# Filler matmuls ahead of the per-edge query selection on TensorE in the attention phase

A Trainium2 kernel in raw Bass, reviewed for correctness before it was run.

## The reference

~~~python
import numpy as np
import jax
import jax.numpy as jnp
def _softmax(x, axis=-1):
    return jax.nn.softmax(x, axis=axis)
def _gelu(x):
    return jax.nn.gelu(x, approximate=True)
def _silu(x):
    return jax.nn.silu(x)
def _sigmoid(x):
    return jax.nn.sigmoid(x)
def _layernorm(x, axis=-1, eps=1e-05):
    m = jnp.mean(x, axis=axis, keepdims=True)
    v = jnp.var(x, axis=axis, keepdims=True)
    return (x - m) / jnp.sqrt(v + eps)
def _scatter_add(tgt, idx, src, axis=0):
    return tgt.at[idx].add(src)
def _segment_sum(src, seg, n):
    return jax.ops.segment_sum(src, seg, n)
kernel_name = 'mk_gnn_resnorm_d4_gnn_r32_f4661f'
def setup_inputs(seed: int=0):
    np.random.seed(seed)
    _w = jnp.asarray
    def _rec_inputs():
        import jax
        import jax.numpy as jnp
        _gk = jax.random.key(seed)
        x = -0.0003713 + 1 * jax.random.normal(jax.random.fold_in(_gk, 1), (3125, 128), jnp.float32)
        _s = jax.random.randint(jax.random.fold_in(_gk, 2), (25000,), 0, 3125, jnp.int32)
        _d = jax.random.randint(jax.random.fold_in(_gk, 3), (25000,), 0, 3125, jnp.int32)
        _loop = jnp.arange(3125, dtype=jnp.int32)
        src = jnp.concatenate([_s, _d, _loop])
        dst = jnp.concatenate([_d, _s, _loop])
        _o = jnp.argsort(dst, stable=True)
        src = src[_o]
        dst = dst[_o]
        edge_weight = 0.000452788 + 0.999756 * jax.random.normal(jax.random.fold_in(_gk, 13), (53125,), jnp.float32)
        return (x, src, dst, edge_weight)
    x, src, dst, edge_weight = _rec_inputs()
    def _L0_gnn_setup():
        import jax, jax.numpy as jnp
        import numpy as np
        EPS = 1e-05
        key = jax.random.key(seed)
        ks = jax.random.split(key, 6)
        N, E, C, L = (3125, 50000, 128, 4)
        x = jax.random.normal(ks[0], (N, C), dtype=jnp.float32)
        edge_index = jax.random.randint(ks[1], (2, E), 0, N, dtype=jnp.int64)
        Wl = jax.random.normal(ks[2], (L, C, C), dtype=jnp.float32) * (1.0 / np.sqrt(C))
        bl = jax.random.normal(ks[3], (L, C), dtype=jnp.float32) * 0.01
        Wr = jax.random.normal(ks[4], (L, C, C), dtype=jnp.float32) * (1.0 / np.sqrt(C))
        ln_w = jnp.ones((L, C), dtype=jnp.float32)
        ln_b = jnp.zeros((L, C), dtype=jnp.float32)
        return {'x': x, 'edge_index': edge_index, 'Wl': Wl, 'bl': bl, 'Wr': Wr, 'ln_w': ln_w, 'ln_b': ln_b}
    _L0_gnn_all = _L0_gnn_setup()
    _L0_gnn_in = {k: v for k, v in _L0_gnn_all.items() if k in ('Wl', 'bl', 'Wr', 'ln_w', 'ln_b')}
    del _L0_gnn_all
    def _L1_gnn_setup():
        import jax, jax.numpy as jnp
        import numpy as np
        N_NODES = 3125
        N_EDGES = 50000
        D_IN = 128
        D_OUT = 128
        key = jax.random.key(seed)
        k1, k2, k3, k4, k5 = jax.random.split(key, 5)
        x = jax.random.normal(k1, (N_NODES, D_IN), dtype=jnp.float32)
        edge_index = jax.random.randint(k2, (2, N_EDGES), 0, N_NODES, dtype=jnp.int64)
        edge_features = jax.random.normal(k3, (N_EDGES,), dtype=jnp.float32)
        bound = 1.0 / np.sqrt(D_IN)
        W = jax.random.uniform(k4, (D_OUT, D_IN), minval=-bound, maxval=bound, dtype=jnp.float32)
        b = jax.random.uniform(k5, (D_OUT,), minval=-bound, maxval=bound, dtype=jnp.float32)
        return {'x': x, 'edge_index': edge_index, 'edge_features': edge_features, 'W': W, 'b': b}
    _L1_gnn_all = _L1_gnn_setup()
    _L1_gnn_in = {k: v for k, v in _L1_gnn_all.items() if k in ('W', 'b')}
    del _L1_gnn_all
    def _L2_gnn_setup():
        import jax, jax.numpy as jnp
        import numpy as np
        N, E, DIM, H = (50000, 25000, 128, 8)
        HD = DIM // H
        EPS = 1e-05
        def _batch_norm(x, g, b):
            mean = jnp.mean(x, axis=0)
            var = jnp.mean((x - mean) ** 2, axis=0)
            return (x - mean) * jax.lax.rsqrt(var + EPS) * g + b
        key = jax.random.key(seed)
        ks = jax.random.split(key, 12)
        s = 1.0 / np.sqrt(DIM)
        inp = {'h': jax.random.normal(ks[0], (N, DIM), jnp.float32), 'src': jax.random.randint(ks[1], (E,), 0, N, jnp.int32), 'dst': jax.random.randint(ks[2], (E,), 0, N, jnp.int32), 'Wq': jax.random.normal(ks[3], (DIM, DIM), jnp.float32) * s, 'Wk': jax.random.normal(ks[4], (DIM, DIM), jnp.float32) * s, 'Wv': jax.random.normal(ks[5], (DIM, DIM), jnp.float32) * s, 'Wo': jax.random.normal(ks[6], (DIM, DIM), jnp.float32) * s, 'bo': jnp.zeros((DIM,), jnp.float32), 'bn1_g': jnp.ones((DIM,), jnp.float32), 'bn1_b': jnp.zeros((DIM,), jnp.float32), 'bn2_g': jnp.ones((DIM,), jnp.float32), 'bn2_b': jnp.zeros((DIM,), jnp.float32), 'W1': jax.random.normal(ks[7], (DIM, 2 * DIM), jnp.float32) * s, 'b1': jnp.zeros((2 * DIM,), jnp.float32), 'W2': jax.random.normal(ks[8], (2 * DIM, DIM), jnp.float32) * (1.0 / np.sqrt(2 * DIM)), 'b2': jnp.zeros((DIM,), jnp.float32)}
        return inp
    _L2_gnn_all = _L2_gnn_setup()
    _L2_gnn_in = {k: v for k, v in _L2_gnn_all.items() if k in ('Wq', 'Wk', 'Wv', 'Wo', 'bo', 'bn1_g', 'bn1_b', 'bn2_g', 'bn2_b', 'W1', 'b1', 'W2', 'b2')}
    del _L2_gnn_all
    def _L3_gnn_setup():
        import jax, jax.numpy as jnp
        import numpy as np
        N_NODES = 3125
        D_IN = 128
        D_OUT = 128
        N_EDGES = 50000
        key = jax.random.key(seed)
        k1, k2, k3, k4 = jax.random.split(key, 4)
        x = jax.random.normal(k1, (N_NODES, D_IN), dtype=jnp.float32)
        edges = jax.random.randint(k2, (2, N_EDGES), 0, N_NODES, dtype=jnp.int32)
        bound = 1.0 / np.sqrt(D_IN)
        W = jax.random.uniform(k3, (D_OUT, D_IN), minval=-bound, maxval=bound, dtype=jnp.float32)
        b = jax.random.uniform(k4, (D_OUT,), minval=-bound, maxval=bound, dtype=jnp.float32)
        return {'x': x, 'edges': edges, 'W': W, 'b': b}
    _L3_gnn_all = _L3_gnn_setup()
    _L3_gnn_in = {k: v for k, v in _L3_gnn_all.items() if k in ('W', 'b')}
    del _L3_gnn_all
    return {'x': x, 'src': src, 'dst': dst, 'edge_weight': edge_weight, 'L0_gnn_Wl': _L0_gnn_in['Wl'], 'L0_gnn_bl': _L0_gnn_in['bl'], 'L0_gnn_Wr': _L0_gnn_in['Wr'], 'L0_gnn_ln_w': _L0_gnn_in['ln_w'], 'L0_gnn_ln_b': _L0_gnn_in['ln_b'], 'L1_gnn_W': _L1_gnn_in['W'], 'L1_gnn_b': _L1_gnn_in['b'], 'L2_gnn_Wq': _L2_gnn_in['Wq'], 'L2_gnn_Wk': _L2_gnn_in['Wk'], 'L2_gnn_Wv': _L2_gnn_in['Wv'], 'L2_gnn_Wo': _L2_gnn_in['Wo'], 'L2_gnn_bo': _L2_gnn_in['bo'], 'L2_gnn_bn1_g': _L2_gnn_in['bn1_g'], 'L2_gnn_bn1_b': _L2_gnn_in['bn1_b'], 'L2_gnn_bn2_g': _L2_gnn_in['bn2_g'], 'L2_gnn_bn2_b': _L2_gnn_in['bn2_b'], 'L2_gnn_W1': _L2_gnn_in['W1'], 'L2_gnn_b1': _L2_gnn_in['b1'], 'L2_gnn_W2': _L2_gnn_in['W2'], 'L2_gnn_b2': _L2_gnn_in['b2'], 'L3_gnn_W': _L3_gnn_in['W'], 'L3_gnn_b': _L3_gnn_in['b']}
def reference(x, src, dst, edge_weight, L0_gnn_Wl, L0_gnn_bl, L0_gnn_Wr, L0_gnn_ln_w, L0_gnn_ln_b, L1_gnn_W, L1_gnn_b, L2_gnn_Wq, L2_gnn_Wk, L2_gnn_Wv, L2_gnn_Wo, L2_gnn_bo, L2_gnn_bn1_g, L2_gnn_bn1_b, L2_gnn_bn2_g, L2_gnn_bn2_b, L2_gnn_W1, L2_gnn_b1, L2_gnn_W2, L2_gnn_b2, L3_gnn_W, L3_gnn_b):
    import jax
    import jax.numpy as jnp
    def _L0_gnn_ref(x, edge_index, Wl, bl, Wr, ln_w, ln_b):
        import jax, jax.numpy as jnp
        import numpy as np
        EPS = 1e-05
        N = x.shape[0]
        src, dst = (edge_index[0], edge_index[1])
        deg = jax.ops.segment_sum(jnp.ones_like(dst, dtype=x.dtype), dst, num_segments=N)
        inv_deg = jnp.where(deg > 0, 1.0 / deg, 0.0)[:, None]
        for l in range(Wl.shape[0]):
            agg = jax.ops.segment_sum(x[src], dst, num_segments=N) * inv_deg
            h = agg @ Wl[l].T + bl[l] + x @ Wr[l].T
            mu = jnp.mean(h, axis=-1, keepdims=True)
            var = jnp.mean(jnp.square(h - mu), axis=-1, keepdims=True)
            h = (h - mu) * jax.lax.rsqrt(var + EPS) * ln_w[l] + ln_b[l]
            x = jax.nn.relu(h)
        return x
    def _L1_gnn_ref(x, edge_index, edge_features, W, b):
        import jax, jax.numpy as jnp
        import numpy as np
        N_NODES = 3125
        N_EDGES = 50000
        D_IN = 128
        D_OUT = 128
        src, dst = (edge_index[0], edge_index[1])
        n = x.shape[0]
        messages = x[src] @ W.T + b
        out = jax.ops.segment_sum(messages, dst, num_segments=n)
        counts = jax.ops.segment_sum(jnp.ones_like(dst, dtype=messages.dtype), dst, num_segments=n)
        counts = jnp.maximum(counts, 1.0)
        out = out / counts[:, None]
        return jax.nn.relu(out)
    def _L2_gnn_ref(h, src, dst, Wq, Wk, Wv, Wo, bo, bn1_g, bn1_b, bn2_g, bn2_b, W1, b1, W2, b2):
        import jax, jax.numpy as jnp
        import numpy as np
        N, E, DIM, H = (50000, 25000, 128, 8)
        HD = DIM // H
        EPS = 1e-05
        def _batch_norm(x, g, b):
            mean = jnp.mean(x, axis=0)
            var = jnp.mean((x - mean) ** 2, axis=0)
            return (x - mean) * jax.lax.rsqrt(var + EPS) * g + b
        n = h.shape[0]
        h_in1 = h
        hn = _batch_norm(h, bn1_g, bn1_b)
        Q = (hn @ Wq).reshape(n, H, HD)
        K = (hn @ Wk).reshape(n, H, HD)
        V = (hn @ Wv).reshape(n, H, HD)
        score = jnp.einsum('ehd,ehd->eh', K[src], Q[dst]) / np.sqrt(HD)
        score = jnp.clip(score, -5.0, 5.0)
        smax = jax.ops.segment_max(score, dst, num_segments=n)
        a = jnp.exp(score - smax[dst])
        asum = jax.ops.segment_sum(a, dst, num_segments=n)
        a = a / asum[dst]
        m = V[src] * a[:, :, None]
        wV = jax.ops.segment_sum(m, dst, num_segments=n).reshape(n, DIM)
        h2 = wV @ Wo + bo
        h2 = h_in1 + h2
        h_in2 = h2
        h3 = _batch_norm(h2, bn2_g, bn2_b)
        h3 = jax.nn.relu(h3 @ W1 + b1) @ W2 + b2
        return h_in2 + h3
    def _L3_gnn_ref(x, edges, W, b):
        import jax, jax.numpy as jnp
        import numpy as np
        N_NODES = 3125
        D_IN = 128
        D_OUT = 128
        N_EDGES = 50000
        num_nodes = x.shape[0]
        src, tgt = (edges[0], edges[1])
        aggregated = jax.ops.segment_sum(x[src], tgt, num_segments=num_nodes)
        counts = jax.ops.segment_sum(jnp.ones_like(tgt, dtype=x.dtype), tgt, num_segments=num_nodes)
        counts = jnp.maximum(counts, 1.0)
        combined = x + aggregated / counts[:, None]
        out = combined @ W.T + b
        return jax.nn.relu(out)
    edge_index = jnp.stack([src, dst])
    x = _layernorm(x + _L0_gnn_ref(x, edge_index, L0_gnn_Wl, L0_gnn_bl, L0_gnn_Wr, L0_gnn_ln_w, L0_gnn_ln_b), axis=-1)
    x = _layernorm(x + _L1_gnn_ref(x, edge_index, edge_weight, L1_gnn_W, L1_gnn_b), axis=-1)
    x = _layernorm(x + _L2_gnn_ref(x, src, dst, L2_gnn_Wq, L2_gnn_Wk, L2_gnn_Wv, L2_gnn_Wo, L2_gnn_bo, L2_gnn_bn1_g, L2_gnn_bn1_b, L2_gnn_bn2_g, L2_gnn_bn2_b, L2_gnn_W1, L2_gnn_b1, L2_gnn_W2, L2_gnn_b2), axis=-1)
    x = _layernorm(x + _L3_gnn_ref(x, edge_index, L3_gnn_W, L3_gnn_b), axis=-1)
    return x
_drawn_inputs = setup_inputs
def setup_inputs(seed=0):
    import zlib
    import numpy as np
    out = dict(_drawn_inputs(seed))
    spreads = {'L0_gnn_ln_w': (1.0, 0.2),
     'L0_gnn_ln_b': (0.0, 0.1),
     'L2_gnn_bo': (0.0, 0.1),
     'L2_gnn_bn1_g': (1.0, 0.2),
     'L2_gnn_bn1_b': (0.0, 0.1),
     'L2_gnn_bn2_g': (1.0, 0.2),
     'L2_gnn_bn2_b': (0.0, 0.1),
     'L2_gnn_b1': (0.0, 0.1),
     'L2_gnn_b2': (0.0, 0.1)}
    factors = {'L0_gnn_bl': 3.876}
    for name, (base, spread) in spreads.items():
        noise = np.random.default_rng([zlib.crc32(name.encode()), seed]).standard_normal(out[name].shape)
        drawn = base * np.exp(spread * noise) if base else spread * noise
        out[name] = jnp.asarray(drawn.astype(out[name].dtype))
    for name, factor in factors.items():
        out[name] = (out[name] * factor).astype(out[name].dtype)
    return out
~~~

## The kernel before

This version passed the check below.

Parts that the change does not touch are left out, as marked.

~~~python
import numpy as np
import concourse.bass as bass
from concourse import mybir
from contextlib import ExitStack, contextmanager
fp32, fp16, bf16, i32 = mybir.dt.float32, mybir.dt.float16, mybir.dt.bfloat16, mybir.dt.int32
ALU = mybir.AluOpType
ACT = mybir.ActivationFunctionType
AX = mybir.AxisListType
N, E, C = 3125, 53125, 128
HEADS, HD = 8, 16
TILE = 125
NT = N // TILE
LANES = 128
CH = -(-E // LANES)
CHP = CH + 24
ROWS, ROWG = 104, CH // 104
NO_NODE = 4000.0
WN = 5
NW = N // WN
WKEYS = WN * NT
WCODES = WN * N
WBLK = NW // TILE
BATCH = 4
NBATCH = -(-NW // BATCH)
OHR = 3
MAGIC = 12582912.0
FAR = 16777216.0
GWN = 25
GW = N // GWN
GKEYS = GWN * NT
SA = 13
GHALF = SA * GWN
BK = 5
GSTEPS = -(-CH // BK)
BLK = 500
NBLK = N // BLK
EPS = 1e-5
GRP = 4
NG = CH // GRP
VW = C + HEADS
# ... lines 41 to 48 left out
GTILES = [group_tiles(g) for g in range(NG)]
assert max(len(ts) for ts in GTILES) <= 2
FIRST_OF = [min(g for g in range(NG) if t in GTILES[g]) for t in range(NT)]
LAST_OF = [max(g for g in range(NG) if t in GTILES[g]) for t in range(NT)]
SPILL = 15
SPRAY = (slice(0, 112), slice(112, TILE))
ALPHA_LN = 4096.0
LN_BOUND = 11.4
# ... lines 57 to 80 left out
def build(nc, x, src, dst, Wl, bl, Wr, ln_w, ln_b, W1g, b1g, Wq, Wk, Wv, Wo, bo, bn1_g, bn1_b,
          bn2_g, bn2_b, W1, b1, W2, b2, W3g, b3g, out):
    ET = mybir.EngineType
    V, S, G, T = nc.vector, nc.scalar, nc.gpsimd, nc.tensor
    dram = lambda name, shape, dt: nc.dram_tensor(name, shape, dt, kind="Internal").ap()
# ... lines 86 to 95 left out
    with ctx:
        def sb(name, shape, dt, scope=ctx):
            return scope.enter_context(nc.sbuf_tensor(name, shape, dt))
        def sem(name):
            return ctx.enter_context(nc.semaphore(name))
        ps = [ctx.enter_context(nc.psum_tensor(f"bank{i}", [128, 512], fp32)) for i in range(8)]
# ... lines 102 to 134 left out
        with s1:
# ... lines 136 to 172 left out
            WT = t("WT", [128, 10, C], fp32)
# ... lines 174 to 204 left out
            FULL = (E - N3) // LANES
            REST = E - N3 - FULL * LANES
            CONSTS = 6
            SETUP_CONSTS = 10
# ... lines 209 to 215 left out
            with nc.Block() as block:
# ... lines 217 to 260 left out
                def _(pool):
                    iota = lambda o, pat, b, cm: G.iota(o, pattern=pat, base=b, channel_multiplier=cm,
                                                        allow_small_or_imprecise_dtypes=True)
                    iota(iota_f[:, :], [[1, 128]], 0, 0).then_inc(consts_ready, 1)
                    iota(iota_p[:, :], [[0, 1]], 0, 1).then_inc(consts_ready, 1)
# ... lines 266 to 287 left out
                def _(dve):
# ... lines 289 to 333 left out
                    st.run(V.tensor_reduce(out=absmax[0:TILE, 0:1], in_=xf[:, :, :], axis=AX.XY, op=ALU.max,
                                           apply_absolute_value=True))
                    V.tensor_copy(absmax[:, 1:2], absmax[:, 0:1]).then_inc(absmax_ready, 1)
                    def select(j):
# ... lines 338 to 358 left out
                    for l in range(3):
                        st.done(V.tensor_reduce(out=bound[:, l:l + 1], in_=lnw_all[:, l, :], axis=AX.X, op=ALU.max,
                                                apply_absolute_value=True))
                        st.done(V.tensor_reduce(out=bound[:, 4 + l:5 + l], in_=lnb_all[:, l, :], axis=AX.X, op=ALU.max,
                                                apply_absolute_value=True))
                    dve.wait_ge(sel_turned, WBLK)
                    decode(slice(split, NW), ps[7][:, 0:TILE], edge_ok[:, 7:8])
# ... lines 366 to 386 left out
                def _(pe):
                    pe.wait_ge(setup_step, SETUP_CONSTS)
                    T.matmul(ps[3][0:TILE, 0:8], zeros_h[0:1, 0:TILE], zeros_h[0:1, 0:8], start=True, stop=False, skip_group_check=True)
                    for g in range(ROWG):
                        pe.wait_ge(ended_ready, g + 1)
                        for j in range(WBLK):
                            last = T.matmul(ps[3][0:TILE, j:j + 1], ended[:, g, j * TILE:(j + 1) * TILE], ones_h[0:ROWS, 0:1],
                                            start=False, stop=(g == ROWG - 1), skip_group_check=True)
                    last.then_inc(chunk0_counted, 1)
                    pe.wait_ge(src_f, 1)
# ... lines 397 to 409 left out
                    pe.wait_ge(edge_ok_ready, 1)
                    T.matmul(ps[3][:, 8:10], ones[:, :], edge_ok[:, 4:6], start=True, stop=True, skip_group_check=True
                             ).then_inc(edge_ok_summed, 1)
        counts_all = sb("counts_all", [128, NT * N + 3], fp16)
        counts = counts_all[0:TILE, 0:NT * N].rearrange("p (s d) -> p s d", s=NT)
        s2 = ExitStack()
        with s2:
# ... lines 417 to 452 left out
            PER_BLK = BLK // (BATCH * WN)
            DEG_LAG = 3
# ... lines 455 to 459 left out
            with nc.Block() as block:
# ... lines 461 to 466 left out
                def _(pool):
                    G.iota(iota_k[:, :].rearrange("p (s d) -> p s d", d=GWN), pattern=[[1, NT], [NT, GWN]], base=0,
                           channel_multiplier=0, allow_small_or_imprecise_dtypes=True).then_inc(gen_consts, 1)
                    G.iota(win_off[:, :], pattern=[[-GKEYS, GW]], base=0, channel_multiplier=0,
                           allow_small_or_imprecise_dtypes=True).then_inc(gen_consts, 1)
                @block.vector
                def _(dve):
# ... lines 474 to 516 left out
                def _(pe):
# ... lines 518 to 526 left out
                    def window(w, slot):
                        a, b = banks(slot)
                        pe.wait_ge(window_free, w + 1)
                        for o in (a, b):
                            T.matmul(o, zeros[:, :], iota_k[:, 0:o.shape[1]], start=True, stop=False, skip_group_check=True)
                        with pe.Fori(0, GSTEPS) as i:
                            n = w * GSTEPS + i
                            for k in range(BK):
                                pe.wait_ge(pair_ready, n * BK + k + 2)
                                T.matmul(a, gen_sl[:, k, 0:TILE], gen_key[:, k, 0:GHALF], start=False, stop=False,
                                         skip_group_check=True)
                                T.matmul(b, gen_sl[:, k, 0:TILE], gen_key[:, k, GHALF:GKEYS], start=False,
                                         stop=False, skip_group_check=True).then_inc(pair_free, 1)
                        for o in (a, b):
                            last = T.matmul(o[:, 0:2], zeros[:, :], iota_k[:, 0:2], start=False, stop=True, skip_group_check=True)
                        last.then_inc(window_done, 1)
                    general = not_all_hit(ET.PE)
                    with pe.If(general <= 0):
                        for n in range(NBATCH):
# ... lines 546 to 548 left out
                            for i in range(in_batch(n)):
                                last = T.matmul(ps[n % 4][0:TILE, i * WKEYS:(i + 1) * WKEYS], oh_sl[n % OHR][:, :, i],
                                                oh_key[n % OHR][:, :, i], start=True, stop=True)
                            last.then_inc(batch_done, 1)
                            for b in degree_blocks_after(n):
# ... lines 554 to 597 left out
        PER = {
# ... lines 599 to 607 left out
        KINDS = ["sage", "sage", "sage", "sage_res", "message", "final"]
        PIN = [0, 1, 0, 1, 0, 1]
        W_AGG = [0, 1, 2, 3, 8, 9]
        W_SELF = [4, 5, 6, 7, None, 9]
        SEMS = {name: sem(name) for name in PER["sage"]}
        FROM_ONE = ("agg_scaled", "y_free", "y_done", "xt_copied", "out_done")
# ... lines 614 to 648 left out
        BIAS_STEPS = 9
# ... lines 650 to 665 left out
        def layers(ls):
            sl = ExitStack()
            with sl:
# ... lines 669 to 693 left out
                LOADS = {"sage": 5, "sage_res": 5, "message": 2, "final": 3}
                loaded = lambda l: 16 * sum(LOADS[KINDS[m]] for m in ls if m <= l)
                w_S = lambda name: SEMS[name]
                with nc.Block() as block:
                    @block.tensor
                    def _(pe):
# ... lines 700 to 721 left out
                        def project(l, b, nt, p):
# ... lines 723 to 725 left out
                            if own:
                                pe.wait_ge(bias_step, BIAS_STEPS * (ls.index(l) + 1))
                                T.matmul(y_ps[p][0:TILE, 0:nt * C], ones3[:, :],
                                         bias_rows[:, 0:nt, :].rearrange("p j c -> p (j c)"), start=True, stop=False, skip_group_check=True)
                                pe.wait_ge(w_S("xt_copied"), at("xt_copied", l, b, 1))
                            pe.wait_ge(w_S("agg_scaled"), at("agg_scaled", l, b, 1))
                            for j in range(nt):
                                y = y_ps[p][0:TILE, j * C:(j + 1) * C]
                                cols = slice(j * TILE, (j + 1) * TILE)
                                if own:
                                    T.matmul(y, xt_sb[:, cols], wt[:, 1, :], start=False, stop=False, skip_group_check=True)
                                last = T.matmul(y, agg_sb[:, cols], wt[:, 0, :], start=not own, stop=True, skip_group_check=own)
                            last.then_inc(w_S("y_done"), 1)
                        def turn_out(b, nt):
# ... lines 740 to 913 left out
                    def _(sp):
# ... lines 915 to 921 left out
                        for l in ls:
# ... lines 923 to 938 left out
                            if l == 0:
                                sp.wait_ge(deg_stored, 16)
                                sp.dma_start(has_edge[:, :], deg_d.rearrange("(t p) -> p t", p=TILE), allow_slow_non_contiguous=True
                                             ).then_inc(deg_cols, 16)
                                for rows in SPRAY:
# ... lines 944 to 969 left out
        Q = carve([TILE, NT + 1, C])
# ... lines 971 to 988 left out
        with s5:
            t = lambda name, shape, dt: sb(name, shape, dt, s5)
            RING = 4
            kv = carve([LANES, RING, GRP, 2 * C])
            prod = carve([LANES, GRP, C])
            VA = [carve([LANES, GRP, VW]) for _ in range(2)]
# ... lines 995 to 997 left out
            oh32 = [shared[:, :].rearrange("p (k n) -> p k n", k=GRP), t("oh32_1", [LANES, GRP, 2 * TILE], fp32)]
            iota_n = t("iota_n", [LANES, 2 * TILE], fp16)
            ident_h = t("ident_h", [LANES, LANES], fp16)
            idx = [t("idx0", [LANES, 2], i32)]
            score = [t(f"score{i}", [LANES, GRP * HEADS], fp32) for i in range(2)]
# ... lines 1003 to 1036 left out
            with s4:
# ... lines 1038 to 1052 left out
                with nc.Block() as block:
# ... lines 1054 to 1066 left out
                    def _(pool):
                        G.iota(iota_n[:, :], pattern=[[1, 2 * TILE]], base=0, channel_multiplier=0,
                               allow_small_or_imprecise_dtypes=True)
                        G.iota(win_start[:, :], pattern=[[-TILE, NT]], base=0, channel_multiplier=0,
                               allow_small_or_imprecise_dtypes=True)
                        pool.wait_ge(counts_saved, 32)
                        G.memset(acc[:, :, :], 0.0)
                        G.memset(oh32[1][:, :, :], 0.0)
                    @block.tensor
                    def _(pe):
                        pe.wait_ge(bn_in, 80)
                        for i, (b, d0, w, t0, nt) in enumerate(order):
# ... lines 1079 to 1081 left out
                            for j in range(nt):
# ... lines 1083 to 1087 left out
                                T.matmul(kv_ps[n % 3][0:TILE, 0:2 * C], hn, wkvq[:, 0:2, :].rearrange("p w c -> p (w c)"),
                                         start=True, stop=True)
                                T.matmul(ps[5 + n % 3][0:TILE, 0:C], hn, wkvq[:, 2, :], start=True, stop=True).then_inc(qkv_done, 1)
                    @block.vector
                    def _(dve):
# ... lines 1093 to 1102 left out
                        V.memset(Q[:, NT, :], 0.0)
                        V.tensor_copy(ident_h[:, :], ident[:, :])
                        dve.wait_ge(att_in, 48)
                        st = Steps(dve, acc_step)
                        st.run(V.tensor_scalar(qidx_f[:, :], dst_l[:, :], float(N - 1), None, ALU.min))
                        st.run(V.tensor_copy(qidx[:, :], qidx_f[:, :]))
                        for i, (b, d0, w, t0, nt) in enumerate(order):
                            for j in range(nt):
                                n = first_tile[i] + j
                                dve.wait_ge(qkv_done, n + 1)
                                V.tensor_scalar(Q[:, t0 + j, :], ps[5 + n % 3][0:TILE, 0:C], 1.0 / float(np.sqrt(HD)),
                                                None, ALU.mult).then_inc(q_copied, 1)
                    @block.scalar
                    def _(act):
                        act.wait_ge(bn_var, 1)
                        S.activation(bcol[:, 2:3], bmv[:, 1:2], ACT.Sqrt, bias=eps_t[:, 0:1]).then_inc(bn_std, 1)
                        act.wait_ge(bn_ready, 1)
                        def norm(i):
                            act.wait_ge(x2_turned, min(i, NBLK) + NBLK if i >= 2 else NBLK + 1)
                            if i >= 2:
                                act.wait_ge(qkv_done, first_tile[i - 1])
                            w = order[i][2]
                            S.activation(hn_T[i % 2][:, 0:w], ps[2 + i % 2][:, 0:w], ACT.Identity,
                                         scale=bcol[:, 4:5], bias=bcol[:, 5:6]).then_inc(hn_ready, 1)
                        norm(0)
                        for i, (b, d0, w, t0, nt) in enumerate(order):
                            if i < NBLK:
                                norm(i + 1)
                            if i >= 2:
                                act.wait_ge(kv_out_done[i % 2], 32 * (i // 2))
                            for j in range(nt):
                                n = first_tile[i] + j
                                act.wait_ge(qkv_done, n + 1)
                                S.copy(kv_out[i % 2][:, j, :], kv_ps[n % 3][0:TILE, 0:2 * C]).then_inc(kv_copied, 1)
            tile_ps = [ps[4 + i][0:TILE, 0:VW] for i in range(2)]
            a_ps = [ps[7][:, 32 * i:32 * i + 32].rearrange("p (k h) -> p k h", h=HEADS) for i in range(2)]
            def windows_spanned(engine):
                return load_registers(nc, engine, flags[0:1, 0:4], NT)[1]
            with nc.Block() as block:
                @block.sync
                def _(sp):
                    sp.dma_start(q_d.rearrange("(t p) c -> p t c", p=TILE), Q[:, 0:NT, :]).then_inc(q_out_done, 16)
                    sp.dma_start(wo[:, :], Wo).then_inc(cols_in, 16)
                    for i, col in ((0, bn2_g), (1, bn2_b), (7, bo), (8, b1[0:C]), (9, b1[C:2 * C]), (10, b2)):
                        sp.dma_start(bcol6[:, i:i + 1], column(col)).then_inc(cols_in, 16)
                    sp.wait_ge(cols_in, 16 * 7)
                    sp.wait_ge(q_out_done, 16)
                @block.gpsimd
                def _(pool):
                    wide = windows_spanned(ET.Pool)
                    def gather(out_rows, table_d, index, signal):
                        G.indirect_dma_start(out=out_rows, out_offset=None, in_=table_d,
                                             in_offset=bass.IndirectOffsetOnAxis(ap=index, axis=0)).then_inc(signal, 16)
                    with pool.If(wide <= 1):
                        for g in range(NG):
                            if g >= RING:
                                pool.wait_ge(va_ready, g - RING + 1)
                            for k in range(GRP):
                                c = g * GRP + k
                                gather(kv[:, g % RING, k, :], kv_d, srcidx[:, c:c + 1], kv_in[g % RING])
                    with pool.Else():
                        pool.wait_ge(oh_ready, 1)
                        pool.sem_inc(pool_waits, 1)
                        pool.wait_ge(q_out_done, 16)
                        pool.sem_inc(pool_waits, 1)
                        with pool.Fori(0, CH) as c:
                            pool.wait_ge(gen_added, c * NT + 1)
                            pool.sem_inc(pool_waits, 1)
                            G.tensor_copy(idx[0][:, 0:1], srcidx[:, bass.ds(c, 1)]).then_inc(gen_idx, 1)
                            G.tensor_copy(idx[0][:, 1:2], qidx[:, bass.ds(c, 1)]).then_inc(gen_idx, 1)
                            pool.wait_ge(gen_idx, c * 2 + 2)
                            pool.sem_inc(pool_waits, 1)
                            gather(kv[:, 0, 0, :], kv_d, idx[0][:, 0:1], gen_in)
                            gather(kv[:, 0, 1, 0:C], q_d, idx[0][:, 1:2], gen_in)
                @block.vector
                def _(dve):
                    wide = windows_spanned(ET.DVE)
                    iota_ps = ps[6][:, 0:2 * TILE]
                    sums_ps = [ps[6][:, 256 + 32 * i:288 + 32 * i] for i in range(2)]
                    V.tensor_copy(iota_ps, iota_n[:, :])
                    V.memset(ps[4][:, :], 0.0).then_inc(att_consts, 1)
                    dve.sem_inc(gen_added, 1)
                    dve.wait_ge(att_consts, 1)
                    def one_hots(n):
                        shape = [LANES, GRP, len(GTILES[n]) * TILE]
                        V.tensor_tensor(oh16[:, n % 4, :, 0:shape[2]], iota_ps[:, 0:shape[2]].unsqueeze(1).to_broadcast(shape),
                                        reldst[:, n * GRP:(n + 1) * GRP].unsqueeze(2).to_broadcast(shape),
                                        ALU.is_equal).then_inc(oh_ready, 1)
                    with dve.If(wide <= 1):
                        one_hots(0)
                        one_hots(1)
                        for g in range(NG):
                            r = g % RING
                            dve.wait_ge(kv_in[r], (g // RING + 1) * 16 * GRP)
                            dve.wait_ge(qe_done, g + 1)
                            if g:
                                dve.wait_ge(score_sum, g)
                            V.tensor_tensor(prod[:, :, :], kv[:, r, :, 0:C],
                                            ps[2 + g % 2][:, 0:GRP * C].rearrange("p (k c) -> p k c", k=GRP),
                                            ALU.mult).then_inc(prod_ready, 1)
                            dve.wait_ge(prod_ready, g + 1)
                            V.tensor_reduce(out=sums_ps[g % 2], in_=prod[:, :, :].rearrange("p k (h c) -> p (k h) c", h=HEADS),
                                            axis=AX.X, op=ALU.add).then_inc(score_sum, 1)
                            dve.wait_ge(score_sum, g + 1)
                            V.tensor_scalar(score[g % 2][:, :], sums_ps[g % 2], 5.0, -5.0, ALU.min, ALU.max).then_inc(score_ready, 1)
                            if g + 2 < NG:
                                one_hots(g + 2)
                            dve.wait_ge(a_ready, g + 1)
                            V.tensor_tensor(VA[g % 2][:, :, 0:C].rearrange("p k (h c) -> p k h c", h=HEADS),
                                            kv[:, r, :, C:2 * C].rearrange("p k (h c) -> p k h c", h=HEADS),
                                            a_ps[g % 2].unsqueeze(3).to_broadcast([LANES, GRP, HEADS, HD]),
                                            ALU.mult).then_inc(va_ready, 1)
                    with dve.Else():
                        dve.sem_inc(oh_ready, 1)
                        with dve.Fori(0, CH) as c:
                            dve.wait_ge(gen_in, (c + 1) * 32)
                            V.tensor_tensor(prod[:, 0, :], kv[:, 0, 0, 0:C], kv[:, 0, 1, 0:C], ALU.mult).then_inc(prod_ready, 1)
                            V.tensor_scalar(rel_all[:, :], win_start[:, :], dst_l[:, bass.ds(c, 1)], None, ALU.add)
                            dve.wait_ge(prod_ready, c + 1)
                            V.tensor_reduce(out=score[0][:, 0:HEADS], in_=prod[:, 0, :].rearrange("p (h c) -> p h c", h=HEADS),
                                            axis=AX.X, op=ALU.add).then_inc(score_sum, 1)
                            dve.wait_ge(score_sum, c + 1)
                            V.tensor_scalar(score[0][:, 0:HEADS], score[0][:, 0:HEADS], 5.0, -5.0, ALU.min, ALU.max).then_inc(gen_score, 1)
                            dve.wait_ge(gen_a, c + 1)
                            V.tensor_tensor(VA[0][:, 0, 0:C].rearrange("p (h c) -> p h c", h=HEADS),
                                            kv[:, 0, 0, C:2 * C].rearrange("p (h c) -> p h c", h=HEADS),
                                            VA[0][:, 0, C:VW].unsqueeze(2).to_broadcast([LANES, HEADS, HD]), ALU.mult)
                            with dve.Fori(0, NT) as w:
                                dve.wait_ge(gen_added, c * NT + w + 1)
                                V.tensor_scalar(oh32[0][:, 0, 0:TILE], iota_n[:, 0:TILE], rel_all[:, bass.ds(w, 1)], None,
                                                ALU.is_equal).then_inc(gen_oh, 1)
                                dve.wait_ge(gen_seg, c * NT + w + 1)
                                V.tensor_tensor(acc[:, bass.ds(w, 1), :], acc[:, bass.ds(w, 1), :],
                                                ps[4][0:TILE, 0:VW].unsqueeze(1), ALU.add).then_inc(gen_added, 1)
                @block.tensor
                def _(pe):
                    pe.wait_ge(att_consts, 1)
                    wide = windows_spanned(ET.PE)
                    def turn(n):
                        pe.wait_ge(oh_ready, n + 1)
                        if n >= 2:
                            pe.wait_ge(ohT_ready, n - 1)
                        bank = ps[n % 2][:, :].bitcast(fp16)
                        for w in range(len(GTILES[n])):
                            for k in range(GRP):
                                last = T.transpose(bank[0:TILE, (w * GRP + k) * LANES:(w * GRP + k + 1) * LANES],
                                                   oh16[:, n % 4, k, w * TILE:(w + 1) * TILE], ident_h[:, :])
                        last.then_inc(tr_done, 1)
                    def pick(n):
                        pe.wait_ge(ohT_ready, n + 1)
                        if n >= 2:
                            pe.wait_ge(prod_ready, n - 1)
                        nw = len(GTILES[n])
                        for k in range(GRP):
                            for w in range(nw):
                                last = T.matmul(ps[2 + n % 2][:, k * C:(k + 1) * C], ohT[n % 2][:, w, k, :], Q[:, GTILES[n][w], :],
                                                start=(w == 0), stop=(w == nw - 1))
                        last.then_inc(qe_done, 1)
                    def sums(n):
                        pe.wait_ge(va_ready, n + 1)
                        pe.wait_ge(oh32_ready, n + 1)
                        for w, tile in enumerate(GTILES[n]):
                            if tile >= 2 and n == FIRST_OF[tile]:
                                pe.wait_ge(tile_taken, tile - 1)
                            for k in range(GRP):
                                last = T.matmul(tile_ps[tile % 2], oh32[n % 2][:, k, w * TILE:(w + 1) * TILE], VA[n % 2][:, k, :],
                                                start=(n == FIRST_OF[tile] and k == 0), stop=(n == LAST_OF[tile] and k == GRP - 1))
                        last.then_inc(seg_done, 1)
                    with pe.If(wide <= 1):
                        for n in range(2):
                            turn(n)
                            pick(n)
                        for g in range(NG):
                            if g + 2 < NG:
                                turn(g + 2)
                            if g:
                                sums(g - 1)
                            if g + 2 < NG:
                                pick(g + 2)
                        sums(NG - 1)
                    with pe.Else():
                        with pe.Fori(0, CH) as c:
                            with pe.Fori(0, NT) as w:
                                pe.wait_ge(gen_oh, c * NT + w + 1)
                                T.matmul(ps[4][0:TILE, 0:VW], oh32[0][:, 0, 0:TILE], VA[0][:, 0, :], start=True,
                                         stop=True).then_inc(gen_seg, 1)
                @block.scalar
                def _(act):
                    wide = windows_spanned(ET.Activation)
                    def copy_turned(n):
                        act.wait_ge(tr_done, n + 1)
                        if n >= 2:
                            act.wait_ge(qe_done, n - 1)
                        nw = len(GTILES[n])
                        S.copy(ohT[n % 2][:, 0:nw, :, :].rearrange("p w k n -> p (w k n)"),
                               ps[n % 2][:, :].bitcast(fp16)[0:TILE, 0:nw * GRP * LANES]).then_inc(ohT_ready, 1)
                    def widen(n):
                        act.wait_ge(oh_ready, n + 1)
                        if n >= 2:
                            act.wait_ge(seg_done, n - 1)
                        w = len(GTILES[n]) * TILE
                        S.copy(oh32[n % 2][:, :, 0:w], oh16[:, n % 4, :, 0:w]).then_inc(oh32_ready, 1)
                    def take_tiles(n):
                        done = [tile for tile in range(NT) if LAST_OF[tile] == n]
                        for tile in done:
                            act.wait_ge(seg_done, n + 1)
                            S.copy(acc[:, tile, :], tile_ps[tile % 2]).then_inc(tile_taken, 1)
                    with act.If(wide <= 1):
                        copy_turned(0)
                        copy_turned(1)
                        widen(0)
                        for g in range(NG):
                            act.wait_ge(score_ready, g + 1)
                            if g >= 2:
                                act.wait_ge(seg_done, g - 1)
                            by_head = score[g % 2][:, :].rearrange("p (k h) -> p k h", h=HEADS)
                            S.activation(a_ps[g % 2], by_head, ACT.Exp)
                            S.activation(VA[g % 2][:, :, C:VW], by_head, ACT.Exp).then_inc(a_ready, 1)
                            if g + 2 < NG:
                                copy_turned(g + 2)
                            if g + 1 < NG:
                                widen(g + 1)
                            if g:
                                take_tiles(g - 1)
                        take_tiles(NG - 1)
                    with act.Else():
                        with act.Fori(0, CH) as c:
                            act.wait_ge(gen_score, c + 1)
                            S.activation(VA[0][:, 0, C:VW], score[0][:, 0:HEADS], ACT.Exp).then_inc(gen_a, 1)
        arena_at[0] = arena_mid
        s6 = ExitStack()
        with s6:
            t = lambda name, shape, dt: sb(name, shape, dt, s6)
            wvT = [carve([C, BLK]) for _ in range(2)]
            h2T = parts_all[0][:, :, :, :].rearrange("p t h c -> p (t h c)").bitcast(fp32)
            rden = carve([TILE, NT, HEADS])
            w1 = t("w1", [C, 2 * C], fp32)
            w2 = t("w2", [C, 2, C], fp32)
            hn = shared[:, 0:BLK]
            hid = [t(f"hid{i}", [C, 2, BLK], fp32) for i in range(2)]
            arena_at[0] = (NT - 1) * N + 16 - (NT - 1) * N % 16
            u = [carve([TILE, BLK // TILE, C]) for _ in range(2)]
            bst = t("bst6", [C, NBLK + 1, 6], fp32)
            bmv = t("bmv6", [C, 2], fp32)
            bcol = bcol6
            b2_added = sem("b2_added")
            stats = t("stats6", [TILE, 4, 6], fp32)
            mv = t("mv6", [TILE, 4, 2], fp32)
            std = t("std6", [TILE, 4], fp32)
            rstd = t("rstd6", [TILE, 4], fp32)
            ff_in = sem("ff_in")
            rden_step = sem("rden_step")
            wv_ready = sem("wv_ready")
            wvt_done = sem("wvt_done")
            wvt_copied = sem("wvt_copied")
            h2_done = sem("h2_done")
            h2_copied = sem("h2_copied")
            h2_stats = sem("h2_stats")
            bn2_step = sem("bn2_step")
            bn2_var = sem("bn2_var")
            bn2_std = sem("bn2_std")
            bn2_ready = sem("bn2_ready")
            hn2_ready = sem("hn2_ready")
            hid_done = sem("hid_done")
            hid_copied = sem("hid_copied")
            ff_done = sem("ff_done")
            u_ready = sem("u_ready")
            u_stats = sem("u_stats")
            u_std = sem("u_std")
            u_normed = sem("u_normed")
            hi_ready = sem("hi_ready")
            u_step = sem("u_step")
            with nc.Block() as block:
                @block.sync
                def _(sp):
                    sp.dma_start(w1[:, :], W1).then_inc(ff_in, 16)
                    sp.dma_start(w2[:, :, :], W2.rearrange("(j f) c -> f j c", j=2)).then_inc(ff_in, 16)
                    sp.wait_ge(h2_copied, NBLK + 1)
                    for rows in SPRAY:
                        sp.dma_start(counts_all[rows, SPILL * N:(NT - 1) * N],
                                     counts_d[rows, 0:(NT - 1 - SPILL) * N]).then_inc(counts_back, 16)
                @block.tensor
                def _(pe):
                    def turn(b, nt, t0):
                        pe.wait_ge(wv_ready, b + 1)
                        if b >= 2:
                            pe.wait_ge(wvt_copied, b - 1)
                        for j in range(nt):
                            last = T.transpose(ps[b % 2][:, j * TILE:(j + 1) * TILE], acc[:, t0 + j, 0:C], ident[0:TILE, 0:TILE])
                        last.then_inc(wvt_done, 1)
                    def hidden(b, w):
                        pe.wait_ge(hn2_ready, b + 1)
                        if b:
                            pe.wait_ge(hid_copied, b)
                        for j in range(2):
                            last = T.matmul(ps[4 + j][:, 0:w], w1[:, j * C:(j + 1) * C], hn[:, 0:w], start=True, stop=True)
                        last.then_inc(hid_done, 1)
                    every = list(blocks())
                    turn(0, 4, 0)
                    for b, d0, w, t0, nt in every:
                        if b < NBLK:
                            turn(b + 1, every[b + 1][4], every[b + 1][3])
                        pe.wait_ge(wvt_copied, b + 1)
                        if b >= 2:
                            pe.wait_ge(h2_copied, b - 1)
                        for j in range(nt):
                            o = ps[2 + b % 2][:, j * TILE:(j + 1) * TILE]
                            T.matmul(o, wo[:, :], wvT[b % 2][:, j * TILE:(j + 1) * TILE], start=True, stop=False)
                            for part in range(2):
                                last = T.matmul(o, x2[:, t0 + j, part, :], ident_a[0:TILE, 4, :], start=False, stop=(part == 1))
# ... lines 1413 to 1415 left out
                    for b, d0, w, t0, nt in every:
# ... lines 1417 to 1421 left out
                        for j in range(nt):
                            y = ps[6 + b % 2][0:TILE, j * C:(j + 1) * C]
                            cols = slice(j * TILE, (j + 1) * TILE)
                            T.matmul(y, hid[b % 2][:, 0, cols], w2[:, 0, :], start=True, stop=False)
                            T.matmul(y, hid[b % 2][:, 1, cols], w2[:, 1, :], start=False, stop=False)
                            last = T.matmul(y, h2T[:, d0 + j * TILE:d0 + (j + 1) * TILE], ident[:, :], start=False, stop=True)
                        last.then_inc(ff_done, 1)
                @block.scalar
# ... lines 1430 to 1526 left out
_INS = ["x", "src", "dst", "L0_gnn_Wl", "L0_gnn_bl", "L0_gnn_Wr", "L0_gnn_ln_w", "L0_gnn_ln_b", "L1_gnn_W", "L1_gnn_b",
        "L2_gnn_Wq", "L2_gnn_Wk", "L2_gnn_Wv", "L2_gnn_Wo", "L2_gnn_bo", "L2_gnn_bn1_g", "L2_gnn_bn1_b",
        "L2_gnn_bn2_g", "L2_gnn_bn2_b", "L2_gnn_W1", "L2_gnn_b1", "L2_gnn_W2", "L2_gnn_b2", "L3_gnn_W", "L3_gnn_b"]
def kernel(**inputs):
# ... lines 1531 to 1534 left out
    for name in _INS:
        a = np.ascontiguousarray(inputs[name])
        arrays[f"in_{name}"] = a
        args.append(nc.dram_tensor(f"in_{name}", a.shape, mybir.dt.from_np(a.dtype), kind="ExternalInput").ap())
    out = nc.dram_tensor("out", (N, C), fp32, kind="ExternalOutput").ap()
# ... lines 1540 to 1542 left out
~~~

## The change

The attention phase leaves TensorE idle between short bursts, and the skill notes that an idle array falls back to half clock. Each call of `pick(n)` now first issues eleven fp16 matmuls of `ident_h` against `iota_n`, alternating between the two halves of the PSUM bank that the call is about to fill. Their values are discarded. The real selection matmuls then overwrite the whole bank with `start=(w == 0)`, so the result and the semaphore protocol are meant to stay as they were.

~~~diff
--- before.py
+++ after.py
@@ -1252,8 +1252,10 @@
                         pe.wait_ge(ohT_ready, n + 1)
                         if n >= 2:
                             pe.wait_ge(prod_ready, n - 1)
                         nw = len(GTILES[n])
+                        for i in range(11):
+                            T.matmul(ps[2 + n % 2][:, (i % 2) * 256:(i % 2) * 256 + 250], ident_h[:, :], iota_n[:, 0:2 * TILE], start=True, stop=True)
                         for k in range(GRP):
                             for w in range(nw):
                                 last = T.matmul(ps[2 + n % 2][:, k * C:(k + 1) * C], ohT[n % 2][:, w, k, :], Q[:, GTILES[n][w], :],
                                                 start=(w == 0), stop=(w == nw - 1))
~~~

## The check

The check is the build for the chip, then a run in the instruction-level simulator with its race detector on. The run must end, and the outputs must be finite and agree with the reference within bounds. The ways it can end:

A. it passes
B. a data race: two accesses to the same memory (SBUF, PSUM or DRAM) that nothing orders, a PSUM bank conflict among them
C. a semaphore race: a wait that different increments can meet, or an increment or clear that is not ordered with a wait and can change what the wait sees
D. deadlock or hang: instructions wait on each other for ever, whether the build finds the cycle, the simulator stops, or the run times out
E. NaN or inf turns up in an output or on the way
F. wrong values: finite, but they differ from the reference by more than the check allows
G. a read of memory that was never written or still holds another tile's data, or an access out of bounds
H. the build refuses the kernel: no space, an operand or instruction that the hardware rules do not allow, or a check of the builder such as low-precision accumulation
I. the chip stops the program with an error

## The review, before the run

**PSUM banks 2 and 3.** These carry the most risk, because the new writes land in a bank that VectorE reads.
- In this block only `pick` writes `ps[2 + n % 2]`, and only the `prod` multiply on VectorE reads it. `turn` uses banks 0 and 1, `sums` uses 4 and 5, `iota_ps` and `sums_ps` use 6, and `a_ps` uses 7.
- The fillers stand after `pe.wait_ge(prod_ready, n - 1)`. `prod_ready` rises once per group, so n - 1 means that the product of group n - 2, the last reader of this bank, has finished. The fillers are therefore covered exactly as the real matmuls are.
- For n = 0 and 1 there is no wait. The bank's earlier reader is ScalarE's `norm` in the preceding block, and the block boundary ends that. The original first `pick` calls relied on the same boundary.
- VectorE reads group n only after `qe_done >= n + 1`. That increment is still on `last`, which is reassigned by the real loop. The fillers precede it in TensorE's order, and the skill's TensorE page says matmuls complete in program order.

**Leftover filler values.** The fillers write columns 0–249 and 256–505. The real matmuls write `k * C:(k + 1) * C` for k = 0..3, which is columns 0–511. Each k opens with `start=True` at w = 0, so it overwrites instead of adding. For nw = 2, the w = 1 matmul adds to what w = 0 just wrote, whose bits are set. No filler value can survive or be summed in.

**Accumulation groups.** Each filler has `start=True, stop=True`, so no group stays open when the next begins. The PSUM page says `start` clears the bits of the whole bank. Nothing in that bank is mid-sum at that point, since the previous group's data has already been consumed. The unchanged loop already restarts groups within one bank for successive k. No `skip_group_check` is needed.

**Operands.**
- `iota_n` is `[LANES, 2 * TILE]` fp16, 128 by 250, and is written in full by `G.iota` in the preceding block. That iota carries no semaphore, but VectorE already reads it in this block through `V.tensor_copy(iota_ps, iota_n[:, :])` on the strength of the block boundary. TensorE has the same ordering.
- `ident_h` is 128 by 128 fp16, written in full by VectorE in the preceding block, and `turn` already reads it.
- Neither tensor is written in this block. Later reuse of their SBUF comes after the block ends.

**Shapes and rules.** The contraction is 128, the output is 128 partitions by 250 fp32, and the moving width is 250, below 512. Each output stays within one 2 KiB bank: byte offset 0 or 1024, length 1000. Both operands are fp16 and the destination is fp32 PSUM.

**Numerics.** The products are the finite integers 0–249 with an identity, so no NaN or inf arises even in the discarded data.

**Semaphores.** No increment or wait is added. `qe_done` still gets one increment per `pick`, 104 in all, matching `dve.wait_ge(qe_done, g + 1)` and ScalarE's `qe_done, n - 1`.

**Deadlock and length.** The fillers wait on nothing new, so the dependency graph has no new edge between engines. There are 104 × 11 = 1144 additional matmuls, which delay TensorE but cannot stall it. The general branch under `pe.Else()` is untouched.

**Least trusted place.** The semaphore-free reads of `iota_n` by TensorE, a reader that tensor did not have before. The block boundary closes this, as it does for `ident_h` and `Q`, both written in the preceding block and read by TensorE here.

Chances: A 95%, B 1.5%, C 0.3%, D 0.7%, E 0.3%, F 0.6%, G 0.5%, H 1%, I 0.1%.

Forecast: A.

## The result

The version passed the check. It also gave the right result on a Trainium2 chip.

## An earlier try

An earlier version of this change failed with a data race:

~~~text
PsumBankConflict: PSUM bank conflict (core 0): PE WRITE(bank7) and the earlier DVE READ(bank7) both use PSUM bank 7, partitions 0-31, and nothing orders them: the earlier instruction is DVE instruction #1180 and engine PE is only synchronized with DVE instructions through #1179. Two engines may not access one 2048-byte PSUM bank within the same 32-partition quadrant at the same time, reads included and whether or not their bytes overlap (here partitions 0-127 on DVE and 0-127 on PE): the bank is one single-ported RAM per partition and the hardware does not arbitrate. On trn2 the NEFF runs to completion and NRT reports TRAINIUM_NC_ERROR_TYPE_PSUM_COLLISION (NRT_EXEC_COMPLETED_WITH_ERR, code 1004), a colliding read can return corrupted data and a colliding Activation or DVE write is mostly dropped; measured for every pairing of a PE write, an Activation read or write and a DVE read or write in one block, clean across quadrants and across banks. Order the two with a semaphore wait, or put them on different banks. (neuron-cc's scheduler fences such pairs, in a pass concourse does not run; Tile serializes the accesses to each PSUM bank.)
[cut]
~~~

From that version to this one:

~~~diff
--- before.py
+++ after.py
@@ -1247,48 +1247,46 @@
                             for k in range(GRP):
                                 last = T.transpose(bank[0:TILE, (w * GRP + k) * LANES:(w * GRP + k + 1) * LANES],
                                                    oh16[:, n % 4, k, w * TILE:(w + 1) * TILE], ident_h[:, :])
                         last.then_inc(tr_done, 1)
                     def pick(n):
                         pe.wait_ge(ohT_ready, n + 1)
                         if n >= 2:
                             pe.wait_ge(prod_ready, n - 1)
                         nw = len(GTILES[n])
+                        for i in range(11):
+                            T.matmul(ps[2 + n % 2][:, (i % 2) * 256:(i % 2) * 256 + 250], ident_h[:, :], iota_n[:, 0:2 * TILE], start=True, stop=True)
                         for k in range(GRP):
                             for w in range(nw):
                                 last = T.matmul(ps[2 + n % 2][:, k * C:(k + 1) * C], ohT[n % 2][:, w, k, :], Q[:, GTILES[n][w], :],
                                                 start=(w == 0), stop=(w == nw - 1))
                         last.then_inc(qe_done, 1)
                     def sums(n):
                         pe.wait_ge(va_ready, n + 1)
                         pe.wait_ge(oh32_ready, n + 1)
                         for w, tile in enumerate(GTILES[n]):
                             if tile >= 2 and n == FIRST_OF[tile]:
                                 pe.wait_ge(tile_taken, tile - 1)
                             for k in range(GRP):
                                 last = T.matmul(tile_ps[tile % 2], oh32[n % 2][:, k, w * TILE:(w + 1) * TILE], VA[n % 2][:, k, :],
                                                 start=(n == FIRST_OF[tile] and k == 0), stop=(n == LAST_OF[tile] and k == GRP - 1))
                         last.then_inc(seg_done, 1)
-                    def stay_busy():
-                        for _ in range(11):
-                            T.matmul(ps[7][:, 64:314], ident_h[:, :], iota_n[:, 0:250], start=True, stop=True, skip_group_check=True)
                     with pe.If(wide <= 1):
                         for n in range(2):
                             turn(n)
                             pick(n)
                         for g in range(NG):
                             if g + 2 < NG:
                                 turn(g + 2)
                             if g:
                                 sums(g - 1)
                             if g + 2 < NG:
                                 pick(g + 2)
-                                stay_busy()
                         sums(NG - 1)
                     with pe.Else():
                         with pe.Fori(0, CH) as c:
                             with pe.Fori(0, NT) as w:
                                 pe.wait_ge(gen_oh, c * NT + w + 1)
                                 T.matmul(ps[4][0:TILE, 0:VW], oh32[0][:, 0, 0:TILE], VA[0][:, 0, :], start=True,
                                          stop=True).then_inc(gen_seg, 1)
                 @block.scalar
                 def _(act):
~~~

## Why

**The bank the fillers share.** `pick(n)` writes fillers and real results to `ps[2 + n % 2]`, which only VectorE's `prod` multiply reads in this block. The reader that must be finished is the product of group n - 2. `pe.wait_ge(prod_ready, n - 1)` stands before the fillers and asks for the products of groups 0 to n - 2.

A second chain says the same. `turn(n)` precedes `pick(n)` on TensorE and waits for `oh_ready >= n + 1`. For n >= 2, VectorE issues `one_hots(n)` in its trip n - 2, after that trip's product.

**Release to the reader.** VectorE reads group n after `dve.wait_ge(qe_done, g + 1)`. The increment stays on `last`, the final real matmul. By the skill's "TensorE: Matmul & The Clock Gate", matmuls complete in program order, so the fillers are done by then.

**Leftover values.** Fillers touch columns 0–249 and 256–505. The real matmuls cover 0–511 in four runs of 128, each opened by `start=(w == 0)`, so every filler value is overwritten.

The fillers also stand before the first real group. Placed between the w = 0 and w = 1 matmuls of a two-tile group, a filler with `start=True` would clear the bank's bits, by the skill's "PSUM — Partial Sum Buffer". It would also set them again in the columns that it writes itself. On the chip the w = 1 matmul would then add to filler values in those columns and overwrite the partial sum in the others (not run).

**Operands.** `iota_n` is written by GpSimd in the preceding block and read without a semaphore by `V.tensor_copy(iota_ps, iota_n[:, :])` in the version that passed before. TensorE additionally waits for `att_consts`, raised by the VectorE instruction after that copy. `ident_h` was already read by `turn`.

**Counts.** CH is 416, so NG is 104. `pick` runs 2 + 102 = 104 times and adds 1144 matmuls, with no new wait or increment.

**What the earlier try decides.** It used the same eleven matmuls and operands, but wrote `ps[7][:, 64:314]` after `pick(g + 2)`. Bank 7 holds `a_ps` in columns 0–63, read by VectorE's `VA` multiply.

At that point in trip g, TensorE's newest tie to VectorE is `oh_ready >= g + 3`, which is `one_hots(g + 2)`. In VectorE's code the very next compute instruction is the `VA` multiply of trip g, so nothing orders that read with the filler. The report's adjacent numbers, #1179 synchronized and #1180 not, fit this. ScalarE's `S.activation(a_ps[g % 2], by_head, ACT.Exp)` also accesses that bank; the printed part of the report names only VectorE.

The columns were disjoint, which does not help: the report says the conflict holds "whether or not their bytes overlap". Moving the fillers into a bank that TensorE already owned at that moment removed the conflict.

**Slips that would break it.** Indexing the other bank, `ps[2 + (n + 1) % 2]`, would write over group n - 1's selected queries; at `pick(n)` the newest product that TensorE is tied to is that of group n - 2. Placing the fillers after `last.then_inc(qe_done, 1)` would race with the product of group n. Neither was run.

**Not settled.** No run separates the `prod_ready` wait from the `oh_ready` chain, so neither is shown to be needed alone. No timing is shown, so whether the fillers gain speed is open. The earlier report implies that the `wide <= 1` branch ran, since `stay_busy` is called only there; nothing shows a run of the `pe.Else()` branch.

## On a chip

The result states that this version also gave the right result on a Trainium2 chip, so correctness for this input does not rest on the simulator alone. The pass leaves open what the fillers do to the array's clock: the skill's "TensorE: Matmul & The Clock Gate" describes the activity window, but no timing of this kernel is shown.

## The review in hindsight

The forecast was right. The deciding step was the bank inventory, "`turn` uses banks 0 and 1, `sums` uses 4 and 5, `iota_ps` and `sums_ps` use 6, and `a_ps` uses 7", joined to the wait that precedes the fillers. The same inventory gives bank 7 to `a_ps`, which ScalarE writes and VectorE reads, and bank 7 is where the earlier try failed.

Two points went unmentioned. The review rested the order against the product of group n - 2 on `prod_ready` alone, which is enough for that order, and did not notice that `turn(n)` already implies it through `oh_ready`. It also named the read of `iota_n` as the place of least trust, though TensorE waits for `att_consts` before it. The earlier try used the same operands, and the conflict reported there was over the bank.

## What to carry to other kernels

When dummy matmuls are added to keep TensorE busy, choose their PSUM bank by ownership at that moment: every other engine's last access to that bank, in the 32-partition quadrants that the fillers write, must already be ordered before the point of issue. Unused columns of a bank that another engine is reading are not free, because the conflict is per bank and 32-partition quadrant, whatever the bytes. A bank that TensorE is about to overwrite is a candidate. Check that the fillers stand after its release wait and before the first real `start=True`, that the real matmuls overwrite every filler column and partition that is read later, and that any other engine's next access to the bank waits for a matmul issued after the fillers.
